# A change to a kernel

A Trainium2 kernel in raw Bass. Each change is traced through the code before it is run; then its result is given, and at the end why.

## The inputs

The reference program's inputs, by name, type and shape:

~~~text
x: float32 [32, 32, 128]
itok_B_0_7: int32 [32]
itok_B_6_14: int32 [32]
itok_B_0_15: int32 [32]
itok_B_0_2: int32 [32]
L0_cond_Wi: float32 [8, 128, 512]
L0_cond_bi: float32 [8, 512]
L0_cond_Wo: float32 [8, 512, 128]
L0_cond_bo: float32 [8, 128]
L0_cond_gamma: float32 [8, 128]
L0_cond_beta: float32 [8, 128]
L1_cond_ln_g: float32 [128]
L1_cond_ln_b: float32 [128]
L1_cond_subj_emb: float32 [32, 64]
L1_cond_hyp_w1: float32 [64, 128]
L1_cond_hyp_b1: float32 [128]
L1_cond_hyp_w2: float32 [128, 128]
L1_cond_hyp_b2: float32 [128]
L1_cond_sty_w1: float32 [128, 64]
L1_cond_sty_b1: float32 [64]
L1_cond_sty_w2: float32 [64, 256]
L1_cond_sty_b2: float32 [256]
L1_cond_router_w: float32 [128, 8]
L1_cond_exp_w1: float32 [8, 128, 512]
L1_cond_exp_b1: float32 [8, 512]
L1_cond_exp_w2: float32 [8, 512, 128]
L1_cond_exp_b2: float32 [8, 128]
L2_cond_down_W: float32 [32, 128]
L2_cond_down_b: float32 [32]
L2_cond_up_W: float32 [128, 32]
L2_cond_up_b: float32 [128]
L2_cond_expert_W: float32 [16, 32, 32]
L2_cond_expert_b: float32 [16, 32]
L2_cond_domain_emb: float32 [16, 32]
L2_cond_ln_gamma: float32 [128]
L2_cond_ln_beta: float32 [128]
L3_cond_w1_nr: float32 [128, 128]
L3_cond_b1_nr: float32 [128]
L3_cond_w2_nr: float32 [128, 128]
L3_cond_b2_nr: float32 [128]
L3_cond_w1_tsr: float32 [128, 128]
L3_cond_b1_tsr: float32 [128]
L3_cond_w2_tsr: float32 [128, 128]
L3_cond_b2_tsr: float32 [128]
L3_cond_w1_sr: float32 [128, 256]
L3_cond_b1_sr: float32 [256]
L3_cond_w2_sr: float32 [256, 128]
L3_cond_b2_sr: float32 [128]
L3_cond_w3_sr: float32 [128, 128]
L3_cond_b3_sr: float32 [128]
L3_cond_gamma: float32 [128]
L3_cond_beta: float32 [128]
~~~

## The kernel

This version passes the check below. Parts that the changes do not touch are left out, as marked.

~~~python
import concourse.bass as bass
from concourse import mybir
from contextlib import ExitStack
F32 = mybir.dt.float32
F32R = mybir.dt.float32r
BF16 = mybir.dt.bfloat16
I32 = mybir.dt.int32
U32 = mybir.dt.uint32
ALU = mybir.AluOpType
ACT = mybir.ActivationFunctionType
AX = mybir.AxisListType
P = 128
D = 128
B, S = 32, 32
NTOK = B * S
GRP = P // S
NG = NTOK // P
NH = 2
GH = NG // NH
BH = B // NH
T = NTOK // NH
FF = 512
NF = FF // P
E0, E1, NSUBJ = 8, 8, 32
A2 = 32
NCOND = 3
NBLK = 18
EH = E1 // 2
POOL_E = 2
RAW = 4
PG = 2
PS = PG * GRP
PT = PG * P
NE = NH * E1
UNITS = ((0, GH), (GH, GH // 2), (GH + GH // 2, GH // 2))
NU = 4
NR = 4
HALF_EXP = -0.5
EULER = 2.718281828459045
C_LNG, C_LNB, C_HB1, C_HB2, C_SB1, C_SB2G, C_SB2B = range(7)
C_B1NR, C_B1TSR, C_B1SR0, C_B1SR1, C_B2SR, C_DB, C_P32, C_L2G, C_L2B = range(7, 16)
C_EB1 = 16
NCOL = C_EB1 + E1 * NF
MATS = {}
NMAT = 0
for _name, _w in (("hyp_w1", 128), ("hyp_w2", 128), ("sty_w1", 64), ("sty_w2", 256), ("subj", 64),
                  ("router", 8), ("ident", 128), ("downT", 32), ("upT", 128), ("exp_b2", 128),
                  ("w1_nr", 128), ("w1_tsr", 128), ("w1_sr", 256), ("w2_sr0", 128), ("w2_sr1", 128),
                  ("w2_nr", 128), ("w2_tsr", 128), ("w3_sr", 128)):
    MATS[_name] = (NMAT, NMAT + _w)
    NMAT += _w
MAT_STYLE = MATS["router"][0]
MAT_EARLY = MATS["w1_nr"][0]
R_BI, R_BO, R_GAM, R_BET, R_B3, R_UB = 0, 512, 640, 768, 896, 1024
NROW = 1152
RW = 8 * NROW // P
def build_program(nc, in_x_t, in_ids_row, in_ids_all, in_ids_j, in_cols, in_mats, in_rows,
                  in_bcast, in_l2tab, in_wi, in_wo, in_w1, out):
    ctx = ExitStack()
    with ctx:
        def sb(name, shape, dt=F32):
            return ctx.enter_context(nc.sbuf_tensor(name, shape, dt))
        def sem(name):
            return ctx.enter_context(nc.semaphore(name))
        x_t = sb("x_t", [P, NTOK])
        ids_row = sb("ids_row", [1, B], I32)
        ids_all = sb("ids_all", [P, 4, B], I32)
        ids_f = sb("ids_f", [P, 4, B])
        ids_j = sb("ids_j", [P, NG], I32)
        cols = sb("cols", [P, NCOL])
        mats = sb("mats", [P, MAT_EARLY])
        bcast = sb("bcast", [P, 2, D])
        rows_p = sb("rows_p", [P, RW])
        rows_q = sb("rows_q", [P, 3, RW], BF16)
        rows3 = sb("rows3", [96, NROW], BF16)
        def parts(name, before):
            with nc.sbuf_tensor(name + "_l3", [P, EH, FF], F32) as after:
                pass
            early = sb(name + "_early", [P, EH, FF], F32R)
            with nc.sbuf_tensor(before, [P, GRP, FF], F32) as place:
                pass
            late = sb(name + "_late", [P, E1 - EH, FF], F32R)
            return lambda e: early[:, e, :] if e < EH else late[:, e - EH, :], place, after
        w1_hi, wi_sel7, a_l3_b = parts("w1_hi", "wi_sel7")
        w1_lo, wo_sel7, l3_b_place = parts("w1_lo", "wo_sel7")
        w2_hi, wi_sel6, _ = parts("w2_hi", "wi_sel6")
        w2_lo, wo_sel6, _ = parts("w2_lo", "wo_sel6")
        with nc.sbuf_tensor("wi_all", [P, E0, FF], F32) as wi_all:
            pass
        w_raw_ring = sb("w_raw", [P, RAW, 2 * FF])
        wi_sel0 = sb("wi_sel0", [P, GRP, FF])
        wo_sel0 = sb("wo_sel0", [P, GRP, FF])
        oh0 = sb("oh0", [96, NTOK], BF16)
        ohc = x_t[0:96, 0:NTOK // 2].bitcast(BF16)
        ohs = sb("ohs", [NSUBJ, B])
        cmask = sb("cmask", [P, NCOND, B])
        half_exp = sb("half_exp", [P, 16])
        euler = sb("euler", [P, GH])
        iota8 = sb("iota8", [P, E1], I32)
        se_t = sb("se_t", [64, B])
        hy1 = sb("hy1", [P, B])
        hy2 = sb("hy2", [P, B])
        st1 = sb("st1", [64, B])
        gam_raw = sb("gam_raw", [P, B])
        gam_abs = sb("gam_abs", [P, B])
        gam_exp = sb("gam_exp", [P, B])
        gam_log = sb("gam_log", [P, B])
        gam_s = sb("gam_s", [P, B])
        bet_s = sb("bet_s", [P, B])
        with nc.sbuf_tensor("wi_sel2", [P, GRP, FF], F32) as wi_sel2, \
                nc.sbuf_tensor("wo_sel2", [P, GRP, FF], F32) as wo_sel2:
            pass
        hid_hi0 = sb("hid_hi0", [P, NF, T], F32R)
        hid_lo0 = sb("hid_lo0", [P, NF, T], F32R)
        with nc.sbuf_tensor("wi_sel1", [P, GRP, FF], F32) as wi_sel1, \
                nc.sbuf_tensor("wo_sel1", [P, GRP, FF], F32) as wo_sel1:
            pass
        hid_hi = [hid_hi0, sb("hid_hi1", [P, NF, T], F32R)]
        hid_lo = [hid_lo0, sb("hid_lo1", [P, NF, T], F32R)]
        def wi_sel(g):
            return (wi_sel0, wi_sel1, wi_sel2, wi_sel1, wi_sel0, wi_sel1, wi_sel6, wi_sel7)[g]
        def wo_sel(g):
            return (wo_sel0, wo_sel1, wo_sel2, wo_sel3, wo_sel0, wo_sel1, wo_sel6, wo_sel7)[g]
        def w_raw(e, k):
            return w_raw_ring[:, e % RAW, k * FF:k * FF + FF]
        h0 = sb("h0", [P, 2, FF])
        h0t = sb("h0t", [P, 2, FF])
        gb0 = sb("gb0", [P, GH, 2 * D])
        y0 = sb("y0", [P, 2, D])
# ... lines 130 to 137 left out
        hn = sb("hn", [P, T])
# ... lines 139 to 145 left out
        with nc.sbuf_tensor("wo_sel3", [P, GRP, FF], F32) as wo_sel3:
            pass
        h2_hi = sb("h2_hi", [P, NH, T], F32R)
        h2_lo = sb("h2_lo", [P, NH, T], F32R)
        logit = sb("logit", [P, GH, E1])
        top = sb("top", [P, GH, 8])
        topi = sb("topi", [P, GH, 8], U32)
        topf = sb("topf", [P, GH, 8])
        dif = sb("dif", [P, GH])
        ratio = sb("ratio", [P, GH])
        wtop = sb("wtop", [P, 3, GH])
        eq1 = sb("eq1", [P, GH, E1])
        eq2 = sb("eq2", [P, GH, E1])
        combf = sb("combf", [P, GH, E1])
        comb_t = sb("comb_t", [E1, NH, T])
        gb = sb("gb", [P, 2, T])
        gated = sb("gated", [P, 2, T])
        acc = sb("acc", [P, NH, T])
        r1 = sb("r1", [P, NR, T])
        l2g = sb("l2g", [P, NG, A2 + 2])
        l2i_f = sb("l2i_f", [P, NG])
        l2i = sb("l2i", [P, NG], I32)
        l2b = sb("l2b", [P, NG])
        old = w_raw_ring[:, :, :].rearrange("p e n -> p (e n)")
        old_wi = wi_sel0[:, :, :].rearrange("p j n -> p (j n)")
        old_wo = wo_sel0[:, :, :].rearrange("p j n -> p (j n)")
        def groups(ap):
            return ap.rearrange("p (g d) -> p g d", d=D)
        bd_h = groups(old[:, 0:2 * T])
        bd_w = groups(old[:, 2 * T:4 * T])
        z3 = groups(old[:, 4 * T:5 * T])
        tt = (old[:, 5 * T:6 * T], l3_b_place[:, 0, :])
        zz = (groups(old[:, 6 * T:7 * T]), groups(l3_b_place[:, 1, :]))
        a_l3 = (old_wi.rearrange("p (k t) -> p k t", k=4), a_l3_b)
        nr_act, tsr_act = [tuple(a[:, k, :] for a in a_l3) for k in (3, 2)]
        a_sr2 = (old_wo[:, 0:T], l3_b_place[:, 2, :])
        mats_l3 = old_wo[:, T:T + NMAT - MAT_EARLY]
        hb = sb("hb", [P, P])
        stat2 = sb("stat2", [P, NG, 6])
        mv2 = sb("mv2", [P, NG, 2])
# ... lines 186 to 196 stand in the diff
            return ps[:, (6, 2)[c], :]
        def bank_comb(c):
            return ps[:, (6, 1)[c], :]
        def first(u):
            return UNITS[u][0] % GH
        def width(u):
            return P * UNITS[u][1]
        def tok(u):
            return slice(P * first(u), P * first(u) + width(u))
        def seqs32(u):
            return slice(S * first(u), S * first(u) + width(u) // GRP)
        def seqs_of(u):
            return slice(GRP * UNITS[u][0], GRP * (UNITS[u][0] + UNITS[u][1]))
        def half(u):
            return UNITS[u][0] // GH
        def bank(u, k):
            return ps[:, ((0, 1, 2), (3, 4, 5), (1, 6, 7))[u][k], 0:width(u)]
        def bank_u(n):
            return ps[:, (3, 4, 5, 7)[n % NU], :]
        S0, S1 = ps[:, 6, :], ps[:, 7, :]
        D_BANK, GB_BANK = ps[:, 6, :], ps[:, 7, :]
        def mat(name, rows=P, first=0):
            a, b = MATS[name]
            if a >= MAT_EARLY:
                return mats_l3[:, a - MAT_EARLY:b - MAT_EARLY]
            return mats[first:first + rows, a:b]
        def col(c, rows=P):
            return cols[0:rows, c:c + 1]
        ld_idrow = sem("ld_idrow")
        ld_ids = sem("ld_ids")
        ld_idj = sem("ld_idj")
        ld_mats = sem("ld_mats")
        ld_mats_l1 = sem("ld_mats_l1")
        ld_mats_l3 = sem("ld_mats_l3")
        ld_rows = sem("ld_rows")
        rows_spread = sem("rows_spread")
        ld_xt = [sem("ld_xt_low"), sem("ld_xt_high")]
        ld_bcast = sem("ld_bcast")
        ld_wi = sem("ld_wi")
        ld_wip = {g: sem(f"ld_wip{g}") for g in range(GH, NG)}
        ld_wop = [sem(f"ld_wop{g}") for g in range(NG)]
        ld_raw = [sem(f"ld_raw{e}") for e in range(RAW)]
        ld_l2 = sem("ld_l2")
        st_out = sem("st_out")
        const_dve = sem("const_dve")
        const_pool = sem("const_pool")
        rows_split = sem("rows_split")
        oh_ready = sem("oh_ready")
        ohc_ready = sem("ohc_ready")
        cmask_ready = sem("cmask_ready")
        l2i_ready = sem("l2i_ready")
        bd_zero = sem("bd_zero")
        bd_ready = sem("bd_ready")
        sty_mm = sem("sty_mm")
        sty_ev = sem("sty_ev")
        sty_act = sem("sty_act")
        pick_dve = sem("pick_dve")
        up0_done = sem("up0_done")
        gelu0_done = sem("gelu0_done")
        tr0_done = sem("tr0_done")
        h0t_done = sem("h0t_done")
        rows0_done = sem("rows0_done")
        gb0_ready = sem("gb0_ready")
        dn0_done = sem("dn0_done")
        var0_ready = sem("var0_ready")
        rs0_ready = sem("rs0_ready")
        x1_ready = sem("x1_ready")
# ... lines 264 to 286 left out
        relu_done = sem("relu_done")
# ... lines 288 to 317 left out
        dve_seq = sem("dve_seq")
# ... lines 319 to 341 left out
        def load_weights(eng, n):
# ... lines 343 to 347 left out
            eng.dma_start(gb[:, n % 2, :], comb_t[e:e + 1, c, :].unsqueeze(1).broadcast_to([1, P, T])).then_inc(ld_gb[n % 2], 16)
# ... lines 349 to 352 left out
        def _(sp):
# ... lines 354 to 357 left out
            sp.dma_start(x_t[:, 0:T], in_x_t[:, 0:T]).then_inc(ld_xt[0], 16)
            sp.dma_start(mats[:, MAT_STYLE:MAT_EARLY], in_mats[:, MAT_STYLE:MAT_EARLY]).then_inc(ld_mats_l1, 16)
            sp.wait_ge(ld_idrow, 16)
            with sp.register("sp_expert") as reg:
                def fetch(g, src, dst, done):
                    for j in range(GRP):
                        b = GRP * g + j
# ... lines 365 to 367 left out
                def fetch_both(g):
                    fetch(g, in_wi, wi_sel(g), ld_wip[g])
# ... lines 370 to 372 left out
                for q in range(3):
                    sp.dma_start(rows3[32 * q:32 * q + 8, :], rows_q[:, q, :]).then_inc(rows_spread, 16)
                fetch(0, in_wo, wo_sel(0), ld_wop[0])
                for g in range(1, GH):
                    fetch(g, in_wo, wo_sel(g), ld_wop[g])
                sp.wait_ge(pick_dve, GH)
                sp.dma_start(x_t[:, T:2 * T], in_x_t[:, T:2 * T]).then_inc(ld_xt[1], 16)
                sp.wait_ge(up0_done, 1)
                fetch(4, in_wi, wi_sel(4), ld_wip[4])
                sp.wait_ge(dn0_done, 1)
                fetch(4, in_wo, wo_sel(4), ld_wop[4])
                load_raw(sp, 0)
                sp.wait_ge(dn0_done, 2)
                sp.wait_ge(up0_done, 4)
                fetch_both(5)
                load_raw(sp, 1)
                fetch_both(6)
                load_raw(sp, 2)
                load_raw(sp, 3)
                fetch_both(7)
                for e in range(RAW, E1):
                    sp.wait_ge(w_hi, 2 * (e - RAW + 1))
                    sp.wait_ge(w_lo_pool, min(POOL_E, e - RAW + 1))
                    sp.wait_ge(w_lo_dve, low_by_dve(e - RAW))
                    load_raw(sp, e)
                    if e < RAW + 2:
                        load_weights(sp, e - RAW)
                load_weights(sp, 2)
                load_weights(sp, 3)
            sp.wait_ge(dn0_done, NG)
            sp.dma_start(mats_l3, in_mats[:, MAT_EARLY:NMAT]).then_inc(ld_mats_l3, 16)
            sp.dma_start(bcast[:], in_bcast).then_inc(ld_bcast, 16)
            for n in range(4, NE):
                load_weights(sp, n)
            for u, (g0, n) in enumerate(UNITS):
                sp.wait_ge(y_ready, u + 1)
                sp.dma_start(out[:, g0:g0 + n, :], zz[half(u)][:, first(u):first(u) + n, :]).then_inc(st_out, 16)
            sp.wait_ge(st_out, 16 * len(UNITS))
# ... lines 411 to 417 stand in the diff
                pe.matmul(S0[0:64, 0:B], mat("subj", NSUBJ), ohs[:], start=True, stop=True).then_inc(sty_mm, 1)
                pe.wait_ge(sty_ev, 1)
                pe.matmul(S1[:, 0:B], mat("hyp_w1", 64), se_t[:], start=True, stop=True).then_inc(sty_mm, 1)
                pe.wait_ge(sty_ev, 2)
                pe.matmul(S0[:, 0:B], mat("hyp_w2"), hy1[:], start=True, stop=True).then_inc(sty_mm, 1)
                pe.wait_ge(sty_ev, 3)
                pe.matmul(S1[0:64, 0:B], mat("sty_w1"), hy2[:], start=True, stop=True).then_inc(sty_mm, 1)
                pe.wait_ge(sty_ev, 4)
                w = mat("sty_w2", 64)
                pe.matmul(S0[:, 0:B], w[:, 0:D], st1[:], start=True, stop=True).then_inc(sty_mm, 1)
                pe.matmul(S1[:, 0:B], w[:, D:2 * D], st1[:], start=True, stop=True).then_inc(sty_mm, 1)
            def keep_warm(n):
                for _ in range(n):
                    pe.matmul(ps[:, 7, :], oh0[:, 0:P], oh0[:, 0:T], start=True, stop=True)
            def l0_up(g):
                if g == 0:
                    pe.wait_ge(rows_spread, 48)
                    pe.wait_ge(oh_ready, 2)
                    pe.wait_ge(ld_xt[0], 16)
                if g == 0:
# ... lines 438 to 454 stand in the diff
                mm.then_inc(up0_done, 1)
            def l0_turn(g):
                pe.wait_ge(gelu0_done, g + 1)
                if g >= GH:
                    pe.wait_ge(h0t_done, g)
                elif g >= 2:
                    pe.wait_ge(h0t_done, g - 1)
                for f in range(NF):
                    mm = pe.transpose(bank_tr(g)[:, P * f:P * f + P], h0[:, g % 2, P * f:P * f + P], ident)
# ... lines 464 to 470 stand in the diff
                pe.matmul(out0[:, 0:3 * D], oh0[:, t], rows3[:, R_BO:R_BO + 3 * D], start=True, stop=False,
                          skip_group_check=True)
                pe.matmul(out0[:, 0:D], x_t[:, t], ident, start=False, stop=False,
                          skip_group_check=True).then_inc(rows0_done, 1)
            def l0_down(g):
                pe.wait_ge(gb0_ready, g + 1)
                pe.wait_ge(h0t_done, g + 1)
                pe.wait_ge(ld_wop[g], 16 * GRP)
                out0 = bank_sm(g)
                for f in range(NF):
                    for j in range(GRP):
                        mm = pe.matmul(out0[S * j:S * j + S, 0:D],
                                       h0t[:, g % 2, P * f + S * j:P * f + S * j + S],
                                       wo_sel(g)[:, j, P * f:P * f + P], start=False,
                                       stop=f == NF - 1, skip_group_check=True)
                mm.then_inc(dn0_done, 1)
            def z_turn(q):
                pe.wait_ge(z1_ready, PG * (q + 1))
                if q >= 2:
                    pe.wait_ge(h0t_done, NG)
                for i in range(PG * (q % 2), PG * (q % 2) + PG):
                    mm = pe.transpose(bank_z(q)[:, P * i:P * i + P], z1[:, i, :], ident)
                mm.then_inc(zt_done, 1)
            def route(c):
                pe.wait_ge(h2_ready, 2 * c + 2)
                for i in range(GH):
                    mm = pe.matmul(bank_route(c)[:, E1 * i:E1 * i + E1], h2[:, P * i:P * i + P], mat("router"),
                                   start=True, stop=True)
                mm.then_inc(route_mm, 1)
            def comb_turn(c):
                pe.wait_ge(comb_ready, c + 1)
                for i in range(GH):
                    mm = pe.matmul(bank_comb(c)[0:E1, P * i:P * i + P], combf[:, i, :], ident, start=True, stop=True)
                mm.then_inc(combt_mm, 1)
            def acc_start(c):
                pe.wait_ge(combt_ready, c + 1)
                pe.matmul(bank_route(c), mat("exp_b2", E1), comb_t[:, c, :], start=True, stop=False,
                          skip_group_check=True)
                for i in range(GH):
                    mm = pe.matmul(bank_route(c)[:, P * i:P * i + P], x1[:, GH * c + i, :], ident, start=False, stop=True,
                                   skip_group_check=True)
                mm.then_inc(acc_mm, 1)
            def l1_up(n):
                c, e = n // E1, n % E1
                if c == 0:
                    pe.wait_ge(w_hi, 2 * (e + 1))
                    if e < POOL_E:
                        pe.wait_ge(w_lo_pool, e + 1)
                    else:
                        pe.wait_ge(w_lo_dve, low_by_dve(e) - 1)
                if e == 0:
                    pe.wait_ge(h2s_ready, 2 * c + 2)
                hi, lo = h2_hi[:, c, :], h2_lo[:, c, :]
                for f in range(NF):
                    u = NF * n + f
                    if u >= NU:
                        pe.wait_ge(relu_done, u - NU + 1)
                        if (u - NU) % 2:
                            pe.wait_ge(hi_act, (u - NU) // 2 + 1)
                    whi, wlo = w1_hi(e)[:, P * f:P * f + P], w1_lo(e)[:, P * f:P * f + P]
                    pe.matmul(bank_u(u), whi, hi, start=True, stop=False)
                    pe.matmul(bank_u(u), whi, lo, start=False, stop=False)
                    pe.matmul(bank_u(u), wlo, hi, start=False, stop=True).then_inc(up1_done, 1)
            def l1_down(n):
                e = n % E1
                if n < E1:
                    pe.wait_ge(w_lo_dve, low_by_dve(e))
                pe.wait_ge(hi_dve, 2 * (n + 1))
                pe.wait_ge(hi_act, 2 * (n + 1))
                pe.wait_ge(lo_dve, 2 * (n + 1))
                pe.wait_ge(lo_pool, 2 * (n + 1))
                if n >= 1:
                    pe.wait_ge(gated_ready, n)
                for f in range(NF):
                    hi, lo = hid_hi[n % 2][:, f, :], hid_lo[n % 2][:, f, :]
                    whi, wlo = w2_hi(e)[:, P * f:P * f + P], w2_lo(e)[:, P * f:P * f + P]
                    pe.matmul(D_BANK, whi, hi, start=f == 0, stop=False)
                    pe.matmul(D_BANK, whi, lo, start=False, stop=False)
                    mm = pe.matmul(D_BANK, wlo, hi, start=False, stop=f == NF - 1)
                mm.then_inc(dn1_done, 1)
            def l2_down(u):
                g0, n = UNITS[u]
                c = g0 // GH
                if c:
                    pe.wait_ge(acc_last, u)
                else:
                    pe.wait_ge(acc_done, E1)
                    pe.wait_ge(acc_ready, NH)
                if u == 1:
                    pe.wait_ge(hi_act, 2 * NE)
                xv = acc[:, c, tok(u)].rearrange("p (g j s) -> p g j s", g=n, j=GRP)
                for j in range(GRP):
                    mm = pe.matmul(bank(u, 2)[A2 * j:A2 * j + A2, 0:S * n], mat("downT"), xv[:, :, j, :],
                                   start=True, stop=True, skip_group_check=True)
                mm.then_inc(dproj_mm, 1)
            def l2_expert(u):
# ... lines 567 to 575 left out
            def l2_residual(u):
                g0, n = UNITS[u]
                for i in range(n):
                    t = slice(P * i, P * i + P)
                    pe.matmul(bank(u, 2)[:, t], oh0[:, t], rows3[:, R_UB:R_UB + D], start=i == 0, stop=False,
# ... lines 581 to 633 left out
            def side(k):
                if k == 2:
                    l0_down(GH + 2)
                    l0_up(GH + 3)
                if k == 3:
                    l0_turn(GH + 3)
                if k == 4:
                    l0_rows(GH + 3)
                if k == 5:
                    l0_down(GH + 3)
                    z_turn(2)
                if k == 8:
                    z_turn(3)
                if k == 14:
                    route(1)
                if k == 17:
                    comb_turn(1)
                if k == 18:
                    acc_start(1)
                if k == 20:
                    l2_down(0)
                if k == 21:
                    l2_expert(0)
                    l2_residual(0)
                if k == 22:
                    l2_up(0)
                if k == 25:
                    z3_turn(0)
            style()
            l0_up(0)
            l0_up(1)
            l0_rows(0)
            l0_turn(0)
            for g in range(GH):
                if g + 2 < GH:
                    l0_up(g + 2)
                if g + 1 < GH:
                    l0_rows(g + 1)
                    l0_turn(g + 1)
# ... lines 673 to 699 stand in the diff
            l3_a(0, 0)
            l3_a(0, 1)
            l1_down(NE - 1)
            l3_a(0, 2)
            l2_down(1)
            l2_down(2)
            l3_a(0, 3)
            l2_expert(1)
            l2_residual(1)
            l2_up(1)
            l2_expert(2)
            l2_residual(2)
            l2_up(2)
            l3_b(0)
            z3_turn(1)
            l3_out(0, 0)
            l3_out(0, 1)
            l3_a(1, 0)
            l3_a(1, 1)
            z3_turn(2)
            l3_out(0, 2)
            l3_a(1, 2)
            l3_a(1, 3)
            l3_out(0, 3)
            l3_b(1)
            l3_a(2, 0)
            l3_a(2, 1)
            l3_out(1, 0)
            l3_out(1, 1)
            l3_out(1, 2)
            l3_out(1, 3)
            l3_a(2, 2)
            l3_a(2, 3)
            l3_b(2)
            for k in range(4):
                l3_out(2, k)
        @block.scalar
        def _(act):
            seq = [0]
# ... lines 739 to 742 left out
            def style():
                act.wait_ge(sty_mm, 1)
                nc.scalar.copy(se_t[:], S0[0:64, 0:B]).then_inc(sty_ev, 1)
                act.wait_ge(ld_ids, 32)
                act.wait_ge(sty_mm, 2)
                nc.scalar.activation(hy1[:], S1[:, 0:B], ACT.Relu, bias=col(C_HB1)).then_inc(sty_ev, 1)
                act.wait_ge(sty_mm, 3)
                nc.scalar.activation(hy2[:], S0[:, 0:B], ACT.Identity, bias=col(C_HB2)).then_inc(sty_ev, 1)
                act.wait_ge(sty_mm, 4)
                nc.scalar.activation(st1[:], S1[0:64, 0:B], ACT.Relu, bias=col(C_SB1, 64)).then_inc(sty_ev, 1)
                act.wait_ge(sty_mm, 6)
                nc.scalar.activation(gam_raw[:], S0[:, 0:B], ACT.Identity, bias=col(C_SB2G)).then_inc(sty_act, 1)
                nc.scalar.activation(bet_s[:], S1[:, 0:B], ACT.Identity, bias=col(C_SB2B)).then_inc(sty_act, 1)
# ... lines 756 to 758 left out
                link(nc.scalar.activation(gam_exp[:], gam_abs[:], ACT.Exp, scale=-1.0))
                nc.scalar.activation(gam_log[:], gam_exp[:], ACT.Ln, bias=1.0).then_inc(sty_act, 1)
            def gelu0(g):
                act.wait_ge(up0_done, g + 1)
                if g >= 2:
                    act.wait_ge(tr0_done, g - 1)
                nc.scalar.activation(h0[:, g % 2, :], bank_up(g), ACT.Gelu).then_inc(gelu0_done, 1)
            def hidden_t(g):
                act.wait_ge(tr0_done, g + 1)
                if g >= 2:
                    act.wait_ge(dn0_done, g - 1)
                nc.scalar.copy(h0t[:, g % 2, :], bank_tr(g)).then_inc(h0t_done, 1)
            def gam_bet(g):
                act.wait_ge(rows0_done, g + 1)
                nc.scalar.copy(gb0[:, g % GH, :], bank_sm(g)[:, D:3 * D]).then_inc(gb0_ready, 1)
            def split_hi(e):
                if e == EH:
                    act.wait_ge(up0_done, NG)
                    act.wait_ge(dn0_done, NG)
                act.wait_ge(ld_raw[e % RAW], 16 * (e // RAW + 1))
                nc.scalar.copy(w1_hi(e), w_raw(e, 0)).then_inc(w_hi, 1)
                nc.scalar.copy(w2_hi(e), w_raw(e, 1)).then_inc(w_hi, 1)
            def ln_affine(q):
                act.wait_ge(zt_done, q + 1)
                if q >= 2:
                    act.wait_ge(route_mm, 1)
                    act.wait_ge(h2s_ready, 2)
                t = slice(PT * (q % 2), PT * (q % 2) + PT)
                nc.scalar.activation(hn[:, t], bank_z(q)[:, t], ACT.Identity, bias=col(C_LNB),
                                     scale=col(C_LNG)).then_inc(hn_ready, 1)
            def square(q):
                act.wait_ge(cen_ready, q + 1)
                if q >= 2:
                    act.wait_ge(acc_mm, 1)
                t = slice(PT * (q % 2), PT * (q % 2) + PT)
                nc.scalar.activation(sq[:, t], cen[:, t], ACT.Square).then_inc(sq_ready, 1)
            def acc_copy(c):
                act.wait_ge(acc_mm, c + 1)
                nc.scalar.copy(acc[:, c, :], bank_route(c)).then_inc(acc_ready, 1)
            def relu(n):
                e = n % E1
                for f in range(NF):
                    u = NF * n + f
                    act.wait_ge(up1_done, u + 1)
                    if u >= NR:
                        wait_r1_used(act, u - NR)
                    c = C_EB1 + NF * e + f
                    nc.scalar.activation(r1[:, u % NR, :], bank_u(u), ACT.Relu, bias=col(c)).then_inc(relu_done, 1)
                    if f % 2:
                        if f == 1:
                            wait_hidden_free(act, n)
                        nc.scalar.activation(hid_hi[n % 2][:, f, :], bank_u(u), ACT.Relu, bias=col(c)).then_inc(hi_act, 1)
            def l2_gelu(u):
                act.wait_ge(dproj_mm, u + 1)
                if u == 1:
                    act.wait_ge(exp_mm, 1)
                nc.scalar.activation(hb[:, seqs32(u)], bank(u, 2)[:, 0:width(u) // GRP], ACT.Gelu,
                                     bias=col(C_DB)).then_inc(hb_ready, 1)
            def x3t_affine(u):
                act.wait_ge(z3t_mm, u + 1)
                nc.scalar.activation(tt[half(u)][:, tok(u)], bank(u, 1), ACT.Identity, bias=col(C_L2B),
                                     scale=col(C_L2G)).then_inc(x3t_ready, 1)
            def l3_gelu(u, k):
                act.wait_ge(l3a_mm, 4 * u + k + 1)
                nc.scalar.activation(a_l3[half(u)][:, k, tok(u)], bank(u, (0, 2, 1, 0)[k]), ACT.Gelu,
                                     bias=col((C_B1NR, C_B1TSR, C_B1SR0, C_B1SR1)[3 - k])).then_inc(l3a_act, 1)
            def l3_gelu2(u):
                act.wait_ge(l3b_mm, u + 1)
                nc.scalar.activation(a_sr2[half(u)][:, tok(u)], bank(u, 2), ACT.Gelu, bias=col(C_B2SR)).then_inc(l3b_act, 1)
            def side(k):
                if k == 2:
                    gelu0(GH + 3)
                if k == 3:
                    hidden_t(GH + 3)
                if k == 4:
                    gam_bet(GH + 3)
                if k in (5, 9):
                    ln_affine(2 + k // 9)
                if k in (7, 11):
                    square(2 + k // 11)
                if k == 18:
                    acc_copy(1)
                if k == 20:
                    l2_gelu(0)
                if k == 25:
                    x3t_affine(0)
            act.dma_start(mats[:, 0:MAT_STYLE], in_mats[:, 0:MAT_STYLE]).then_inc(ld_mats, 16)
            act.dma_start(rows_p[:], in_rows).then_inc(ld_rows, 16)
            style()
            softplus()
            gelu0(0)
            gelu0(1)
            gam_bet(0)
            for g in range(GH - 2):
                hidden_t(g)
                gelu0(g + 2)
                gam_bet(g + 1)
            hidden_t(GH - 2)
            gam_bet(GH - 1)
            hidden_t(GH - 1)
            ln_affine(0)
            gelu0(GH)
            square(0)
# ... lines 862 to 873 stand in the diff
            hidden_t(GH + 2)
            gam_bet(GH + 2)
            split_hi(2)
            for n in range(1, NE):
                relu(n)
                side(2 * n)
                for e in later_splits(n):
                    split_hi(e)
                side(2 * n + 1)
            l3_gelu(0, 0)
            l3_gelu(0, 1)
            l3_gelu(0, 2)
            l2_gelu(1)
            l2_gelu(2)
            l3_gelu(0, 3)
            l3_gelu2(0)
            x3t_affine(1)
            l3_gelu(1, 0)
            l3_gelu(1, 1)
            x3t_affine(2)
            l3_gelu(1, 2)
            l3_gelu(1, 3)
            l3_gelu2(1)
            for k in range(4):
                l3_gelu(2, k)
            l3_gelu2(2)
        @block.vector
        def _(dve):
            V = nc.vector
            seq = [0]
            def link(ins):
                seq[0] += 1
                ins.then_inc(dve_seq, 1)
                dve.wait_ge(dve_seq, seq[0])
            def by_seq(ap, n):
                return ap.unsqueeze(2).broadcast_to([ap.shape[0], n, S])
            def tables():
                V.memset(euler[:], EULER)
# ... lines 912 to 925 left out
                V.tensor_scalar(oh0[:].rearrange("p (b s) -> p b s", s=S), by_seq(ids_f[0:96, 0, :], B),
# ... lines 927 to 933 left out
            def cond_rows():
                dve.wait_ge(dn0_done, NG)
                V.tensor_scalar(ohc.rearrange("p (b s) -> p b s", s=S), by_seq(ids_f[0:96, 3, :], B),
                                col(C_P32, 96), None, ALU.is_equal).then_inc(ohc_ready, 1)
            def l2_tables():
                dve.wait_ge(ld_l2, 16 * NG)
                dve.wait_ge(bd_zero, 2)
                for j in range(GRP):
# ... lines 942 to 944 left out
            def pick_wi(g):
# ... lines 946 to 950 left out
                for j in range(GRP):
                    b = GRP * g + j
# ... lines 953 to 955 left out
                ins.then_inc(pick_dve, 1)
# ... lines 957 to 963 left out
            def l0_norm(g):
# ... lines 965 to 969 left out
                V.scalar_tensor_tensor(x1[:, g, :], y0[:, i, :], rs0[:, i, 1:2], gb0[:, g % GH, D:2 * D],
                                       ALU.mult, ALU.add).then_inc(x1_ready, 1)
                dve.wait_ge(x1_ready, g + 1)
# ... lines 973 to 983 left out
            def split_lo(e):
                if e == EH:
                    dve.wait_ge(dn0_done, NG)
                for k in (1,) if e < POOL_E else (0, 1):
                    dve.wait_ge(w_hi, 2 * e + k + 1)
                    V.tensor_tensor((w1_lo, w2_lo)[k](e), w_raw(e, k),
                                    (w1_hi, w2_hi)[k](e).bitcast(F32), ALU.subtract).then_inc(w_lo_dve, 1)
# ... lines 991 to 1044 left out
            def comb_copy(c):
                dve.wait_ge(combt_mm, c + 1)
                V.tensor_copy(comb_t[:, c, :], bank_comb(c)[0:E1, :]).then_inc(combt_ready, 1)
# ... lines 1048 to 1056 left out
            def gate(n):
# ... lines 1058 to 1061 left out
                V.tensor_tensor(gated[:, n % 2, :], D_BANK, gb[:, n % 2, :], ALU.mult).then_inc(gated_ready, 1)
            def gate_last(u):
# ... lines 1064 to 1068 left out
                link(V.tensor_tensor(gated[:, i, t], D_BANK[:, t], gb[:, i, t], ALU.mult))
                V.tensor_tensor(acc[:, NH - 1, t], acc[:, NH - 1, t], gated[:, i, t], ALU.add).then_inc(acc_last, 1)
            def l2_block(u):
# ... lines 1072 to 1074 left out
                for j in range(GRP):
# ... lines 1076 to 1119 left out
            def side(k):
# ... lines 1121 to 1127 left out
                if k in (5, 7):
                    l1_ln(GH + k // 2)
                if k in (6, 10):
                    time_norm_a(2 + k // 10)
                if k in (8, 12):
                    time_norm_b(2 + k // 12)
                if k in (9, 13):
                    time_norm_c(2 + k // 13)
                if k == 20:
                    cond_rows()
                if k == 15:
                    top2(1)
                if k == 16:
                    combine(1)
                if k == 18:
                    comb_copy(1)
                if k == 19:
                    l2_tables()
                if k == 21:
                    l2_block(0)
                if k == 23:
                    l2_sum(0)
                if k == 24:
                    l2_norm(0)
            tables()
            with dve.register("dve_expert") as reg:
                for g in range(GH):
                    pick_wi(g)
            style()
            for g in range(GH):
                l0_sum(g)
                if g >= 1:
                    l0_norm(g - 1)
                if g >= 2:
                    l1_ln(g - 2)
            l0_norm(GH - 1)
            l1_ln(GH - 2)
            time_norm_a(0)
            l1_ln(GH - 1)
# ... lines 1167 to 1181 stand in the diff
            split_lo(2)
            for n in range(1, NE):
                side(2 * n)
                hid_split(n)
                gate(n - 1)
                side(2 * n + 1)
                for e in later_splits(n):
                    split_lo(e)
            gate_last(1)
            gate_last(2)
            l2_block(1)
            l2_block(2)
            mask(0, 0, l3a_act, 4, nr_act, l3a_mask)
            l2_sum(1)
            l2_norm(1)
            l2_sum(2)
            mask(0, 2, l3b_act, 1, a_sr2, l3b_mask)
            l2_norm(2)
            l3_sum(0)
            mask(1, 0, l3a_act, 8, nr_act, l3a_mask)
            mask(1, 2, l3b_act, 2, a_sr2, l3b_mask)
            l3_norm(0)
            l3_sum(1)
            mask(2, 0, l3a_act, 12, nr_act, l3a_mask)
            mask(2, 2, l3b_act, 3, a_sr2, l3b_mask)
            l3_norm(1)
            l3_sum(2)
            l3_norm(2)
        @block.gpsimd
        def _(pool):
            G = nc.gpsimd
            seq = [0]
            def link(ins):
                seq[0] += 1
                ins.then_inc(pool_seq, 1)
                pool.wait_ge(pool_seq, seq[0])
            def inv_sqrt(src, tmp, dst, scale, eps, ready):
                link(G.tensor_scalar(tmp, src, scale, eps, ALU.mult, ALU.add))
                G.tensor_tensor(dst, tmp, half_exp[:, 0:tmp.shape[-1]], ALU.pow).then_inc(ready, 1)
# ... lines 1221 to 1318 left out
def lay_out(i, np):
# ... lines 1320 to 1337 left out
    put(C_DB, np.tile(i["L2_cond_down_b"], GRP))
# ... lines 1339 to 1341 left out
    cols[:, C_EB1:] = i["L1_cond_exp_b1"].reshape(E1 * NF, P).T
    mats = np.zeros((P, NMAT), f4)
    parts = dict(hyp_w1=i["L1_cond_hyp_w1"], hyp_w2=i["L1_cond_hyp_w2"], sty_w1=i["L1_cond_sty_w1"],
                 sty_w2=i["L1_cond_sty_w2"], subj=i["L1_cond_subj_emb"], router=i["L1_cond_router_w"],
                 ident=np.eye(P, dtype=f4), downT=i["L2_cond_down_W"].T,
                 upT=np.tile(i["L2_cond_up_W"].T, (GRP, 1)), exp_b2=i["L1_cond_exp_b2"],
# ... lines 1348 to 1350 left out
    for name, m in parts.items():
# ... lines 1352 to 1374 left out
    return {
        "x_t": x.reshape(NTOK, D).T,
        "ids_row": ids[0].reshape(1, B),
        "ids_all": np.broadcast_to(np.stack(ids)[None], (P, 4, B)),
        "ids_j": np.repeat(ids[2].reshape(NG, GRP).T, A2, axis=0),
# ... lines 1380 to 1388 left out
def kernel(**inputs):
# ... lines 1390 to 1404 left out
    return got.transpose(1, 0, 2).reshape(B, S, D)
~~~

## The check

Each version is built for the chip and then run in the instruction-level simulator with its race detector on. The run must end, and the outputs must be finite and agree with the reference within bounds. A version can fail by a data race, a semaphore race, a deadlock, NaN or inf, wrong values, a read of memory that it has not written, or a refusal by the build. The simulator fills memory that was never written with NaN and refuses most reads of bytes that still belong to an earlier tile.

## Change 1, to the kernel above

~~~diff
--- before.py
+++ after.py
@@ -186,11 +186,11 @@
         rs2 = sb("rs2", [P, 2, NG])
         ps = ctx.enter_context(nc.psum_tensor("ps", [P, 8, 512], F32))
         def bank_up(g):
-            return ps[:, 3 * (g % 2) if g < GH else 0, :]
+            return ps[:, 3 * (g % 2) if g <= GH + 1 else 0, :]
         def bank_tr(g):
             return ps[:, 1 + 3 * (g % 2) if g < GH else 1, :]
         def bank_sm(g):
-            return ps[:, (2, 5, 7, 6)[g] if g < GH else 2, :]
+            return ps[:, (2, 5, 7, 6, 2, 5)[g] if g <= GH + 1 else 2, :]
         def bank_z(q):
             return ps[:, 4 if q < 2 else 1, :]
         def bank_route(c):
@@ -411,7 +411,7 @@
         @block.tensor
         def _(pe):
             ident = mat("ident")
-            W = (5, 4, 2, 6)
+            W = (5,3,0,3,1)
             def style():
                 pe.wait_ge(ld_mats, 16)
                 pe.wait_ge(oh_ready, 1)
@@ -438,17 +438,17 @@
                     pe.wait_ge(ld_mats_l1, 16)
                 if g == GH:
                     pe.wait_ge(ld_xt[1], 16)
-                if g < GH:
-                    pe.wait_ge(pick_dve, g + 1)
-                else:
-                    pe.wait_ge(ld_wip[g], 16 * GRP)
                 if g >= GH:
-                    pe.wait_ge(gelu0_done, g)
+                    pe.wait_ge(gelu0_done, g if g > GH + 2 else g - 1)
                 elif g >= 2:
                     pe.wait_ge(gelu0_done, g - 1)
                 out0 = bank_up(g)
                 pe.matmul(out0, oh0[:, P * g:P * g + P], rows3[:, R_BI:R_BI + FF], start=True, stop=False,
                           skip_group_check=True)
+                if g < GH:
+                    pe.wait_ge(pick_dve, g + 1)
+                else:
+                    pe.wait_ge(ld_wip[g], 16 * GRP)
                 for j in range(GRP):
                     mm = pe.matmul(out0[S * j:S * j + S, :], x_t[:, P * g + S * j:P * g + S * j + S],
                                    wi_sel(g)[:, j, :], start=False, stop=True, skip_group_check=True)
@@ -464,7 +464,7 @@
                 mm.then_inc(tr0_done, 1)
             def l0_rows(g):
                 if g >= GH:
-                    pe.wait_ge(x1_ready, g)
+                    pe.wait_ge(x1_ready, g if g > GH + 2 else g - 1)
                 if g == 2:
                     pe.wait_ge(sty_act, 2)
                 out0, t = bank_sm(g), slice(P * g, P * g + P)
@@ -673,27 +673,25 @@
                 l0_down(g)
             l0_up(GH)
             z_turn(0)
+            l0_rows(GH)
+            l0_up(GH + 1)
+            z_turn(1)
+            l0_turn(GH)
+            l0_rows(GH + 1)
+            l0_down(GH)
+            l0_turn(GH + 1)
+            l0_down(GH + 1)
             keep_warm(W[0])
-            l0_rows(GH)
-            z_turn(1)
-            keep_warm(W[1])
-            l0_turn(GH)
-            keep_warm(W[2])
-            l0_down(GH)
-            l0_up(GH + 1)
-            keep_warm(W[3])
             route(0)
-            l0_rows(GH + 1)
-            l0_turn(GH + 1)
             l1_up(0)
-            l0_down(GH + 1)
             comb_turn(0)
             l0_up(GH + 2)
             acc_start(0)
             l0_turn(GH + 2)
-            l0_rows(GH + 2)
             for n in range(1, NE):
                 l1_up(n)
+                if n == 1:
+                    l0_rows(GH + 2)
                 side(2 * n)
                 l1_down(n - 1)
                 side(2 * n + 1)
@@ -862,12 +860,12 @@
             ln_affine(1)
             gam_bet(GH)
             hidden_t(GH)
+            gelu0(GH + 1)
+            square(1)
+            gam_bet(GH + 1)
             split_hi(0)
-            square(1)
-            gelu0(GH + 1)
+            hidden_t(GH + 1)
             split_hi(1)
-            gam_bet(GH + 1)
-            hidden_t(GH + 1)
             relu(0)
             gelu0(GH + 2)
             acc_copy(0)
@@ -1167,15 +1165,15 @@
             time_norm_b(0)
             time_norm_a(1)
             time_norm_b(1)
-            split_lo(0)
             time_norm_c(0)
             l0_sum(GH)
             time_norm_c(1)
+            split_lo(0)
             l0_norm(GH)
             top2(0)
             combine(0)
+            comb_copy(0)
             hid_split(0)
-            comb_copy(0)
             split_lo(1)
             l0_sum(GH + 1)
             l0_norm(GH + 1)
~~~

### Trace

1. Hunks, in order.
 - `bank_up`: groups 4 and 5 now use PSUM banks 0 and 3 (GH = 4); groups 6 and 7 stay on bank 0.
 - `bank_sm`: groups 4 and 5 now use banks 2 and 5; groups 6 and 7 stay on 2.
 - `W`: only `W[0]` = 5 is used, so five warm matmuls go into bank 7.
 - `l0_up`: the `pick_dve`/`ld_wip` waits move behind the `rows3` matmul; the `gelu0_done` wait loosens to g-1 for g = 4, 5, 6.
 - `l0_rows`: the `x1_ready` wait loosens to g-1 for g = 4, 5, 6.
 - TensorE order: groups 4 and 5 are finished before `route(0)`; `l0_rows(GH + 2)` moves behind `l1_up(1)`.
 - ScalarE order: `gelu0(5)`, `square(1)`, `gam_bet(5)` now precede `split_hi(0)`.
 - VectorE order: `split_lo(0)` moves later, and `comb_copy(0)` goes before `hid_split(0)`.

2. Can `l0_up` overwrite an unread bank? For g = 4, bank 0 was last filled by group 2, and the wait is `gelu0_done` >= 3, so gelu 0, 1 and 2 are done. For g = 5, bank 3 was last filled by group 3 and the wait is 4, which includes gelu 3. For g = 6, bank 0 held group 4 and the wait is 5. For g = 7 the wait is 7, which covers group 6. All four match the new banks.

3. Is the early first matmul of `l0_up` fed? It reads `oh0` and `rows3`, guarded at g = 0 by `pe.wait_ge(rows_spread, 48)` and `pe.wait_ge(oh_ready, 2)`. The selected weights and `x_t` are read by the later matmuls, behind `pick_dve` or `ld_wip`; the `ld_xt[1]` wait remains ahead at g = 4. This one closes.

4. Does `l0_rows` overwrite an unread bank? Group 4 takes bank 2 from group 0 and waits `x1_ready` >= 3. Group 5 takes bank 5 from group 1 and waits 4. Group 6 takes bank 2 from group 4 and waits 5, so `l0_norm(4)` is done. Group 7 waits 7. The ScalarE readers `gam_bet` of the same groups are covered by `pe.wait_ge(gb0_ready, g + 1)` in each earlier `l0_down`. Slot reuse in `gb0[:, g % GH, :]` follows the same waits. Among the L0 groups themselves the rotation is sound.

5. Can the new TensorE order deadlock? `l0_up(5)` needs `ld_wip[5]`, fetched after `dn0_done` >= 2 and `up0_done` >= 4, both reached by then. `l0_turn(4)` needs `gelu0_done` >= 5, which ScalarE gives before `ln_affine(1)`. `l0_rows(5)` needs `x1_ready` >= 4, from `l0_norm(3)`. `l0_turn(5)` needs `gelu0(5)`, which is placed before `split_hi(0)`. `l0_down(5)` needs `hidden_t(5)`, which needs `tr0_done` >= 6 and `dn0_done` >= 4. On VectorE, `l0_sum(4)` follows `time_norm_c(0)`, and `l0_down(4)` does not need the route. `comb_copy(0)` needs `comb_turn(0)`, which stands behind `l1_up(0)`; units 0 to 3 there skip `if u >= NU`, so no cycle forms through `hid_split(0)`. `l1_up(1)` needs `relu_done` up to 4, given by `relu(0)`. No cycle in the printed lines.

6. Who else uses the banks just handed to groups 4 and 5? `bank_u` is `(3, 4, 5, 7)[n % NU]`. `l1_up(0)` writes bank 3 (u = 0), 4 (u = 1), 5 (u = 2) and 7 (u = 3).
 - Bank 3: `gelu0(5)` read it; `l0_turn(5)` waited `gelu0_done` >= 6. Safe.
 - Bank 4: read by `ln_affine(1)`, which precedes `split_hi(0)` on ScalarE; `l1_up(0)` waits `w_hi` >= 2. Safe.
 - Bank 7: group 2 was consumed before `l0_rows(4)`, by `x1_ready` >= 3. The warm matmuls are on the same engine, and matmuls complete in program order.
 - Bank 5: now holds group 5's down projection, columns 0 to 127, and must be checked against its VectorE reader.

7. When is bank 5 of group 5 read? `gam_bet(5)` reads columns D to 3D on ScalarE before `split_hi(0)`, so that read is done before `l1_up(0)`. Columns 0 to D are the result that the VectorE chain `l0_sum(GH + 1)`, `l0_norm(GH + 1)` must consume; the body of `l0_sum` is left out, but no other printed step takes that result to `x1`. The VectorE order is `comb_copy(0)`, `hid_split(0)`, `split_lo(1)`, `l0_sum(5)`.

8. Does `l1_up(0)` wait for that read? Its waits are `w_hi` >= 2, `w_lo_pool` >= 1 and `h2s_ready` >= 2; none names `x1_ready` or the group 5 sum. `comb_copy(0)`, ahead of `l0_sum(5)` on VectorE, waits `combt_mm` >= 1, which comes from `comb_turn(0)` behind `l1_up(0)` on TensorE. So the u = 2 matmul, `start=True` over all 512 columns of bank 5, certainly lands before `l0_sum(5)` can read. The Trainium skill says a first matmul in a group overwrites its output. Group 5's sum then reads an expert hidden unit instead. In the old text bank 2 held group 5, and no `bank_u` entry is 2.

9. Is that overwrite also a race, or only a wrong value? The first overwrite is ordered before the read through step 8's chain, so it alone yields finite wrong values. The next writer of bank 5 is u = 6 in `l1_up(1)`. Its waits are `relu_done` >= 3, plus `w_hi` >= 4 and `w_lo_pool` >= 2; since u - NU = 2 is even, `hi_act` is not waited on at that unit. Between `l1_up(0)` and `l1_up(1)`, TensorE runs `comb_turn(0)`, `l0_up(6)`, `acc_start(0)` and `l0_turn(6)`. These wait on `comb_ready`, `gelu0_done`, `combt_ready` and `h0t_done`, all reached without `l0_sum(5)`. `l0_rows(6)`, which used to stand before `l1_up(1)` with `x1_ready` >= 6, is now behind it and waits only 5.

10. So the u = 6 write on TensorE and the `l0_sum(5)` read on VectorE of bank 5 have no printed order. The Pool order behind `w_lo_pool` is left out; an unseen dependency there could supply one. The Trainium skill also states that a TensorE write and a VectorE read of one bank and quadrant at once are a collision, not a stall.

11. Remaining places. `split_lo(0)` still precedes `split_lo(1)`, so the `w_lo_dve` counts keep their order. `h0` and `h0t` reuse: `gelu0(5)` needs `tr0_done` >= 4 and `hidden_t(5)` needs `dn0_done` >= 4; both stay. Bank 6 for `route(0)`: group 3 was consumed by `x1_ready` >= 4 ahead of `l0_rows(5)`. These hold.

12. Weighing: bank 5 is shared by group 5's result and `l1_up`. The destroyed value is certain and would show in the final comparison. The unordered pair, u = 6 against `l0_sum(5)`, lies in the run itself, so the race detector should meet it first. The forecast is a data race on PSUM bank 5, with wrong values as the alternative should the unseen Pool order close the pair.

Verdict before the run: it fails with a data race (chance of passing: 4 in 100).

### Result

The version failed with a data race.

~~~text
PsumBankConflict: PSUM bank conflict (core 0): PE WRITE(ps) and the earlier DVE READ(ps) both use PSUM bank 5, partitions 0-31, and nothing orders them: the earlier instruction is DVE instruction #113 and engine PE is only synchronized with DVE instructions through #107.
Prior Instruction I-2363 : DVE BNStats wait:S[dn0_done]>=6 out=[dt.float32@stat0_set+6:[[12, 128], [1, 6]]] in=[dt.float32@ps_set+2560:[[4096, 128], [1, 128]]]  update:S[dve_seq]++1
Current Instruction I-805 :  PE Matmult wait:S[relu_done]>=3 out=[dt.float32@ps_set+2560:[[4096, 128], [1, 512]]] in=[dt.float32r@h2_hi_set:[[1024, 128], [1, 512]], dt.float32r@w1_hi_early_set+768:[[2048, 128], [1, 128]]] start_tensor_calc=True stop_tensor_calc=False tile_size=(128, 128) tile_position=(0, 0) 
~~~

## Trying a fix

Steps 9 and 10 found it: `PE Matmult`, `relu_done>=3`, is u = 6; DVE `BNStats` #113, `dn0_done>=6`, is group 5's sum, beyond PE's known #107. Bank 5 belongs to `bank_u`. Group 5 needs bank 2, hence `x1_ready` >= 5; group 6 needs 6.

~~~diff
--- before.py
+++ after.py
@@ -191,5 +191,5 @@
             return ps[:, 1 + 3 * (g % 2) if g < GH else 1, :]
         def bank_sm(g):
-            return ps[:, (2, 5, 7, 6, 2, 5)[g] if g <= GH + 1 else 2, :]
+            return ps[:, (2, 5, 7, 6)[g] if g < GH else 2, :]
         def bank_z(q):
             return ps[:, 4 if q < 2 else 1, :]
@@ -465,5 +465,5 @@
             def l0_rows(g):
                 if g >= GH:
-                    pe.wait_ge(x1_ready, g if g > GH + 2 else g - 1)
+                    pe.wait_ge(x1_ready, g if g > GH else g - 1)
                 if g == 2:
                     pe.wait_ge(sty_act, 2)
@@ -678,10 +678,10 @@
             z_turn(1)
             l0_turn(GH)
-            l0_rows(GH + 1)
             l0_down(GH)
             l0_turn(GH + 1)
-            l0_down(GH + 1)
             keep_warm(W[0])
             route(0)
+            l0_rows(GH + 1)
+            l0_down(GH + 1)
             l1_up(0)
             comb_turn(0)
@@ -863,8 +863,8 @@
             gelu0(GH + 1)
             square(1)
-            gam_bet(GH + 1)
             split_hi(0)
             hidden_t(GH + 1)
             split_hi(1)
+            gam_bet(GH + 1)
             relu(0)
             gelu0(GH + 2)
~~~

No L0 result is then in a `bank_u` bank during `l1_up`, and each reuse of bank 2 waits for its last reader. The new risk is a cycle: `split_lo(0)` waits for `split_hi(0)` ahead of `l0_norm(4)`, so `gam_bet(5)` moves behind both splits; `l0_rows(5)` moves behind `route(0)`. `z_turn(1)` still likely orders group 3 before bank 6 is reused. The unseen Pool order leaves some doubt. Chance of passing: 84 in 100.

The patched version passed the check.

The pass bears out the cause and is consistent with the new order making no cycle; the patched version was not run on a chip. The patch cures the fault: group 5 leaves bank 5, and bank 2 waits for its last reader. It gives up part of the change: `l0_rows(5)` comes after `route(0)` and `gam_bet(5)` after both splits. That order rested partly on left-out Pool lines and was not tested alone. No other printed place needs mending.

## Why change 1 failed

The next writer of a PSUM bank and 32-partition quadrant, when it is on another engine, must be ordered, directly or through other waits, after the last reader of the result in it; the rule comes from the message and the Trainium skill's PSUM page. Before the change `bank_sm` gave group 5 bank 2, absent from `bank_u`, and `l0_rows` waited `x1_ready` >= g. A chip would be harmed: the overwrite follows from the code, and that page says simultaneous access raises `PSUM_COLLISION` (not run).

The trace in hindsight. The forecast was right. Steps 6 to 10 decided it, and they hold.

The failing run settles the doubt in step 10: the left-out Pool order behind `w_lo_pool` did not close the pair. Steps 7 and 10 rested on left-out lines, the body of `l0_sum` and the Pool order, and step 9 on the left-out Pool producers; step 9 also did not list the `ld_wip[6]` wait of `l0_up(6)`, which does not order the sum. The certain overwrite of steps 8 and 9 is not in the message, being ordered. The patched version removes both by taking group 5 out of bank 5. In it `l0_rows(5)` follows `route(0)`, so step 11's cover for bank 6 no longer applies; the `z1_ready` >= 4 wait of `z_turn(1)` likely supplies it.

To carry over. When a change moves a result to another PSUM bank, list every other user of that bank, a rotating one such as `bank_u` included, and check that each next writer on another engine in the same quadrants is ordered after the last reader of the result, for example by its own wait or through a chain of others.
